# A change to a kernel

A Trainium2 kernel in raw Bass. Each change is traced through the code before it is run; then its result is given, and at the end why.

## The inputs

From the reference program:

~~~python
kernel_name = 'mk_xattn_ffn_d2_seqx_r4_0f9454'
~~~

The reference program's inputs, by name, type and shape:

~~~text
x: float32 [1, 2048, 256]
ctx_1024: float32 [1, 1601, 256]
L0_xattn_Wq: float32 [256, 128]
L0_xattn_Wk: float32 [256, 128]
L0_xattn_Wv: float32 [256, 128]
L0_xattn_Wo: float32 [128, 256]
L0_xattn_bo: float32 [256]
L0_xattn_Wfc: float32 [256, 256]
L0_xattn_ln_gamma: float32 [256]
L0_xattn_ln_beta: float32 [256]
L0_ffn_router_w: float32 [8, 256]
L0_ffn_expert_bias: float32 [8]
L0_ffn_w1: float32 [8, 512, 256]
L0_ffn_w3: float32 [8, 512, 256]
L0_ffn_w2: float32 [8, 256, 512]
L0_ffn_sw1: float32 [2, 512, 256]
L0_ffn_sw3: float32 [2, 512, 256]
L0_ffn_sw2: float32 [2, 256, 512]
L1_xattn_Wq_c: float32 [256, 256]
L1_xattn_bq_c: float32 [256]
L1_xattn_Wk_s: float32 [256, 256]
L1_xattn_bk_s: float32 [256]
L1_xattn_Wv_s: float32 [256, 256]
L1_xattn_bv_s: float32 [256]
L1_xattn_Wq_s: float32 [256, 256]
L1_xattn_bq_s: float32 [256]
L1_xattn_Wk_c: float32 [256, 256]
L1_xattn_bk_c: float32 [256]
L1_xattn_Wv_c: float32 [256, 256]
L1_xattn_bv_c: float32 [256]
L1_xattn_Wg: float32 [256, 512]
L1_xattn_bg: float32 [256]
L1_ffn_gate_W: float32 [8, 256]
L1_ffn_expert_W: float32 [8, 256, 256]
L1_ffn_out_W: float32 [256, 256]
~~~

## The kernel

This version passes the check below. Parts that the changes do not touch are left out, as marked.

~~~python
import concourse.bass as bass
from concourse import mybir
from contextlib import ExitStack
F32 = mybir.dt.float32
F32R = mybir.dt.float32r
I32 = mybir.dt.int32
ALU = mybir.AluOpType
ACT = mybir.ActivationFunctionType
AX = mybir.AxisListType.X
ds = bass.ds
P = 128
D = 256
DC = D // P
S = 2048
NT = S // P
# ... lines 16 to 19 left out
E = 8
NSH = 2
F = 512
EPS = 1e-5
BIG = 3.0e38
RT = 256
FULL = 2 * S // RT
HALF = E - 1
NR = FULL + HALF
# ... lines 29 to 33 left out
def build(nc, A, out):
    top = ExitStack()
    with top:
        def sb(ctx, name, shape, dt=F32):
            return ctx.enter_context(nc.sbuf_tensor(name, shape, dt))
# ... lines 39 to 58 left out
        def sems(ctx, names):
            got = [free_sems.pop(0) for _ in names.split()]
            def give_back():
                for s in got:
                    nc.gpsimd.sem_clear(s)
                free_sems.extend(got)
            ctx.callback(give_back)
            return got
        waiting_loads = []
        def start_loads(sp):
            for dst, dram, sem in waiting_loads:
                sp.dma_start(dst, dram.rearrange("(c p) n -> p c n", p=P)).then_inc(sem, 16)
            waiting_loads.clear()
        def request_shared(ctx, tag, e, raw):
            loaded = sems(ctx, f"{tag}ld1 {tag}ld3 {tag}ld2")
            for k, w in enumerate(("w1T", "w3T", "w2T")):
                waiting_loads.append((raw[:, k * DC * F:(k + 1) * DC * F].rearrange("p (c n) -> p c n", n=F if k < 2 else D),
                                      A[w][e], loaded[k]))
            return loaded
        def closing_expert(raw, w_hi, w_lo, XT_hi, XT_lo, w12, pos, rows_out, first_back, second_back, raw_loaded, Wt_hi, Wt_lo):
            tag = "s1"
            NB, FC, TB = S // 512, F // P, 4
            with ExitStack() as ctx:
# ... lines 82 to 86 left out
                (hd, sd, gd, ghi, glo, yd, yf) = sems(ctx, " ".join(tag + s for s in "hd sd gd ghi glo yd yf".split()))
                gathered = sems(ctx, "gathered0 gathered1 gathered2 gathered3")
                (routed_added, stat, inv, normal, turned, t_high, t_low, next_high, next_low) = sems(
# ... lines 90 to 106 left out
                def _(sp):
                    sp.wait_ge(stored_results, 16 * NR)
                    for k, name in enumerate(("L1_xattn_Wq_cT", "L1_xattn_Wk_cT", "L1_xattn_Wv_cT", "L1_xattn_Wq_sT",
                                              "L1_xattn_Wk_sT", "L1_xattn_Wv_sT")):
                        sp.dma_start(raw[:, k * DC * D:(k + 1) * DC * D].rearrange("p (c n) -> p c n", c=DC),
                                     A[name].rearrange("(c p) n -> p c n", p=P)).then_inc(raw_loaded[k], 16)
                @blk.gpsimd
                def _(pool):
# ... lines 115 to 132 left out
                    pool.dma_start(rows_out[(FULL - 1) * RT:FULL * RT, :].rearrange("(t p) d -> p t d", p=P),
                                   raw[:, 0:RT // P * D].rearrange("p (t d) -> p t d", d=D)).then_inc(stored_results, 16)
                    pool.wait_ge(stored_results, 16 * NR)
# ... lines 136 to 142 left out
                def _(act):
# ... lines 144 to 146 left out
                    def hi(b, c):
                        act.wait_ge(gd, b * FC + c + 1)
                        act.activation(g_hi[:, c, :], gate[:, c % 2, :], ACT.Copy).then_inc(ghi, 1)
# ... lines 150 to 157 left out
                    def next_weight(k):
                        act.wait_ge(raw_loaded[k], 16)
                        act.activation(Wt_hi[:, k, :], raw[:, k * DC * D:(k + 1) * DC * D], ACT.Copy).then_inc(next_high, 1)
                    def token_high(b, h):
                        x = slice((b * TB + 2 * h) * P, (b * TB + 2 * h + 2) * P)
                        act.wait_ge(turned, 2 * b + h + 1)
                        act.activation(XT_hi[:, :, x], turning[h].rearrange("p (c n) -> p c n", c=DC),
                                       ACT.Copy).then_inc(t_high, 1)
# ... lines 166 to 182 left out
                def _(dve):
# ... lines 184 to 218 left out
                    def next_weight(k):
                        dve.wait_ge(next_high, k + 1)
                        dve.tensor_tensor(Wt_lo[:, k, :], raw[:, k * DC * D:(k + 1) * DC * D], Wt_hi[:, k, :].bitcast(F32),
                                          ALU.subtract).then_inc(next_low, 1)
                    def token_low(b, h):
                        x = slice((b * TB + 2 * h) * P, (b * TB + 2 * h + 2) * P)
# ... lines 225 to 251 left out
                def _(pe):
                    def hidden(b, c):
# ... lines 254 to 256 left out
                        x = slice(b * 512, (b + 1) * 512)
                        for which in range(2):
                            for k in range(DC):
                                m = mm3(pe, banks[2 * (c % 2) + which][:, :], up(w_hi, which, k, c),
                                        up(w_lo, which, k, c), XT_hi[:, k, x], XT_lo[:, k, x], k == 0, k == DC - 1)
                        m.then_inc(hd, 1)
                    def result(b, c):
# ... lines 264 to 266 left out
                        for t in range(TB):
                            m = mm3(pe, results[t], g_hi[:, c, t * P:(t + 1) * P], g_lo[:, c, t * P:(t + 1) * P],
                                    down(w_hi, c), down(w_lo, c), c == 0 and t % 2 == 0, c == FC - 1 and t % 2 == 1)
# ... lines 270 to 294 left out
        def experts(raw, loads, w_hi, w_lo, XT_hi, XT_lo, Fx, LG, w12, pos, table):
            NB, FC, TB = S // 512, F // P, 4
            W = DC * F * 2 + FC * D
            RB = RT // P
            NL = NCH + 1
            assert FULL == 16 and HALF == 7 and RT == 2 * P and E * RT >= S
            rows_in = nc.dram_tensor("token_rows", (S, D), F32, kind="Internal").ap()
            rows_out = nc.dram_tensor("routed_results", (NCH * P, D), F32, kind="Internal").ap()
            def up(t, par, which, c, m):
                o = which * DC * F + c * F + m * P
                return t[:, par, o:o + P]
            def down(t, par, m):
                o = 2 * DC * F + m * D
                return t[:, par, o:o + D]
            def piece(k):
                return slice(k * DC * F, (k + 1) * DC * F)
            def two(t):
                return t.rearrange("p (c n) -> p c n", c=DC)
            FIRST, FORE, SMALL, REAR, LAST = range(5)
            TRIPLE = (FORE, SMALL, REAR)
            ROUNDS = (HALF - 1) // 2
            def full_of(j):
                return j - (j + 1) // 3
            def is_small(j):
                return j % 3 == 2 and j < NR
            def chunks_of(j):
                return [2 * FULL + (j - 2) // 3] if is_small(j) else [RB * full_of(j) + t for t in range(RB)]
            def chunks_came(j):
                return sum(len(chunks_of(i)) for i in range(j % 2, j + 1, 2))
            def over_slots(eng, body):
                body(FIRST, 0, 0, 0, 0, chunks_came(1))
                with eng.Fori(0, ROUNDS) as k:
                    for u in range(1, 7):
                        body(TRIPLE[(u - 1) % 3], k * 6 + u, u % 2, k * 4 + full_of(u - (u % 3 == 2)), k * 2 + (u - 1) // 3,
                             k * 5 + chunks_came(u + 1))
                for j in range(6 * ROUNDS + 1, NR):
                    body(LAST if j == NR - 1 else TRIPLE[(j - 1) % 3], j, j % 2, full_of(j - is_small(j)), (j - 1) // 3,
                         chunks_came(j + 1))
            with ExitStack() as outer:
                xr = sb(outer, "rxr", [P, 2, RB, D])
                x_hi, x_lo = split_pair(outer, "rx", [P, 2, DC, RT])
                lists = sb(outer, "lists", [P, NL], mybir.dt.uint32)
                (l0, l1, l2, xl0, xl1, td, xhi, xlo, whi, w0, w1, w2) = sems(
# ... lines 338 to 349 stand in the diff
                        pool.wait_ge(td, j + 1)
                    for t, q in enumerate(chunks_of(j)):
                        pool.indirect_dma_start(xr[:, j % 2, t, :], None, rows_in[:, :],
                                                bass.IndirectOffsetOnAxis(ap=lists[:, q:q + 1], axis=0))\
# ... lines 354 to 363 stand in the diff
                    act.activation(x_hi[:, par, :, 0:n], two(bank)[:, :, 0:n], ACT.Copy).then_inc(xhi, 1)
                def rows_low(dve, j, par, bank, n=RT):
                    dve.wait_ge(xhi, j + 1)
                    dve.tensor_tensor(x_lo[:, par, :, 0:n], two(bank)[:, :, 0:n], x_hi[:, par, :, 0:n].bitcast(F32),
                                      ALU.subtract).then_inc(xlo, 1)
                def row_transposes(pe, par, came, bank, n=RT):
                    pe.wait_ge(rows_in_done[par], came * 16)
# ... lines 371 to 374 left out
                    m.then_inc(td, 1)
                with ExitStack() as ctx:
# ... lines 377 to 390 left out
                    hits = xr[:, :, :, :].rearrange("p b t d -> p (b t d)")[:, NI:NI + (NR + HALF) * E]\
                        .rearrange("p (i e) -> p i e", e=E)
                    t3, LG2, oh1, oh2, slot = (sb(ctx, n, [P, NT, E]) for n in ("t3", "LG2", "oh1", "oh2", "slot"))
# ... lines 394 to 401 left out
                    te = sb(ctx, "te", [P, NR + 1])
                    found = sb(ctx, "found", [P, NR + HALF])
# ... lines 404 to 408 left out
                    hot_r = [t[:, 0, 0:NT * P].rearrange("p (i n) -> p i n", n=P) for t in (w_hi, w_lo)]
                    hot_c = [t[:, 0, NT * P:NT * (P + NL)].rearrange("p (i n) -> p i n", n=NL) for t in (w_hi, w_lo)]
                    (s_whi, s_wlo, hd, sd, gd, ghi, glo, yd, yf) = sems(
                        ctx, " ".join("s0" + s for s in "whi wlo hd sd gd ghi glo yd yf".split()))
                    (made, known, whole, ch, counted, ranked, far, near, weighed, placed, tabled, hot0, hot1, listing) = sems(
# ... lines 414 to 426 left out
                    @blk.sync
                    def _(sp):
                        for b in range(NB):
                            sp.dma_start(rows_in[b * 512:(b + 1) * 512, :].rearrange("(i p) d -> p i d", p=P),
                                         Fx[:, b * TB * D:(b + 1) * TB * D].rearrange("p (i d) -> p i d", d=D))\
# ... lines 432 to 438 stand in the diff
                                  channel_multiplier=0).then_inc(made, 1)
                        pool.iota(lim_i.rearrange("p (h e i) -> p h e i", h=2, e=E), pattern=[[-P, 2], [0, E], [RT, E]], base=P,
                                  channel_multiplier=0).then_inc(made, 1)
                        pool.iota(tl_i.rearrange("p (i e) -> p i e", e=E), pattern=[[1, NCH], [0, E]], base=0,
                                  channel_multiplier=0).then_inc(made, 1)
# ... lines 444 to 452 left out
                        pool.memset(te[:, NR:NR + 1], float(E + 1)).then_inc(known, 1)
# ... lines 454 to 464 left out
                    def _(act):
                        for k in range(3):
                            act.wait_ge(loads[k], 16)
                            act.activation(w_hi[:, 1, piece(k)], raw[:, piece(k)], ACT.Copy).then_inc(s_whi, 1)
# ... lines 469 to 472 left out
                        def hi(b, c):
                            act.wait_ge(gd, b * FC + c + 1)
                            act.activation(g_hi[:, c, :], gate[:, c % 2, :], ACT.Copy).then_inc(ghi, 1)
                        for b in range(NB):
                            for c in range(FC):
# ... lines 478 to 487 left out
                                if b == NB - 1 and c:
                                    split_high(act, 0, 0, c - 1)
# ... lines 490 to 492 left out
                    def _(dve):
                        for k in range(3):
                            dve.wait_ge(s_whi, k + 1)
                            dve.tensor_tensor(w_lo[:, 1, piece(k)], raw[:, piece(k)], w_hi[:, 1, piece(k)].bitcast(F32),
# ... lines 497 to 647 left out
                    def _(pe):
                        pe.sem_inc(td, 2)
                        pe.wait_ge(s_wlo, 2)
                        def hidden(b, c):
# ... lines 652 to 654 left out
                            x = slice(b * 512, (b + 1) * 512)
                            for which in range(2):
                                for k in range(DC):
                                    m = mm3(pe, banks[2 * (c % 2) + which][:, :], up(w_hi, 1, which, k, c),
                                            up(w_lo, 1, which, k, c), XT_hi[:, k, x], XT_lo[:, k, x], k == 0, k == DC - 1)
                            m.then_inc(hd, 1)
                        def result(b, c):
# ... lines 662 to 664 left out
                            for t in range(TB):
                                m = mm3(pe, results[t], g_hi[:, c, t * P:(t + 1) * P], g_lo[:, c, t * P:(t + 1) * P],
                                        down(w_hi, 1, c), down(w_lo, 1, c), c == 0 and t % 2 == 0, c == FC - 1 and t % 2 == 1)
# ... lines 668 to 696 left out
                        row_transposes(pe, 0, chunks_came(0), counts)
                        result(NB - 1, FC - 1)
                with ExitStack() as ctx:
                    sil = sb(ctx, "rsil", [P, 2, RT])
                    gate = sb(ctx, "rgate", [P, 2, RT])
# ... lines 702 to 707 stand in the diff
                        ctx, "half_up half_silu half_gated half_turned half_high half_low")
                    tbank, gbank = banks[2], banks[3]
                    half_h = [wide[:, 1024:1536], wide[:, 1536:2048]]
# ... lines 711 to 722 stand in the diff
                        gather(pool, 2)
                        gather(pool, 3)
                        for j in range(NR - 1):
                            n = len(chunks_of(j))
                            first = P * chunks_of(j)[0]
# ... lines 728 to 730 left out
                            if j + 4 < NR:
# ... lines 732 to 735 left out
                    def _(act):
# ... lines 737 to 739 left out
                        def hi(g, c):
                            act.wait_ge(gd, g * FC + c + 1 + 2)
                            act.activation(g_hi[:, c, :], gate[:, c % 2, :], ACT.Copy).then_inc(ghi, 1)
# ... lines 743 to 745 left out
                        def half_highs(s):
                            act.wait_ge(half_turned, s + 1)
                            act.activation(h_hi[:, :], gbank[:, :], ACT.Copy).then_inc(half_high, 1)
                        def results(j, dst, n=RB):
                            act.wait_ge(yd, j + 1)
                            act.wait_ge(ysf, j + 1)
                            act.activation(dst[:, 0:n * D].rearrange("p (t d) -> p t d", d=D),
                                           wide[:, 0:512 * n].rearrange("p (t n) -> p t n", n=512)[:, :, 0:D],
                                           ACT.Copy).then_inc(ye, 1)
                        def last_weight(j, par, n):
                            act.wait_ge(yd, n)
                            split_high(act, j, par, 2)
                        def slot(kind, j, par, g, s, came):
                            nxt = (act, j + 1, 1 - par)
                            if kind == SMALL:
                                rows_high(*nxt, tbank[:, :])
                                split_high(*nxt, 0)
                                split_high(*nxt, 1)
                                half_silus(s)
                                results(j - 1, ys[:, 1 - par, :])
                                last_weight(j + 1, 1 - par, j)
                                return
                            silu(g, 0)
                            if kind in (FORE, LAST):
                                split_high(*nxt, 0)
                                silu(g, 1)
                                hi(g, 0)
                                results(j - 1, ys[:, 1 - par, :])
                                split_high(*nxt, 1)
                                if kind == FORE:
                                    rows_high(*nxt, tbank[:, :], P)
                                silu(g, 2)
                                hi(g, 1)
                                silu(g, 3)
                                hi(g, 2)
                                if kind == LAST:
                                    hi(g, 3)
                                    last_weight(j + 1, 1 - par, j)
                                    results(j, raw)
                                else:
                                    last_weight(j + 1, 1 - par, j)
                                    hi(g, 3)
                                return
                            if kind == REAR:
                                half_highs(s)
                            silu(g, 1)
                            split_high(*nxt, 0)
                            hi(g, 0)
                            rows_high(*nxt, tbank[:, :])
                            silu(g, 2)
                            hi(g, 1)
                            if kind == REAR:
                                results(j - 1, ys[:, 1 - par, :], 1)
                            split_high(*nxt, 1)
                            silu(g, 3)
                            hi(g, 2)
                            if kind == REAR:
                                last_weight(j + 1, 1 - par, j)
                            else:
                                split_high(*nxt, 2)
                            hi(g, 3)
                        over_slots(act, slot)
                    @blk.vector
                    def _(dve):
                        def gated(g, c):
                            dve.wait_ge(glo, g * FC + c + 1)
                            dve.wait_ge(sd, g * FC + c + 1)
                            dve.tensor_tensor(gate[:, c % 2, :], sil[:, c % 2, :], banks[c % 2][:, RT:2 * RT],
                                              ALU.mult).then_inc(gd, 1)
                        def lo(g, c):
                            dve.wait_ge(ghi, g * FC + c + 1)
                            dve.tensor_tensor(g_lo[:, c, :], gate[:, c % 2, :], g_hi[:, c, :].bitcast(F32),
                                              ALU.subtract).then_inc(glo, 1)
                        def half_gates(s):
                            dve.wait_ge(half_silu, s + 1)
                            dve.wait_ge(half_up, s * 2 + 2)
                            dve.tensor_tensor(half_gate[:, :], half_gate[:, :], half_h[1], ALU.mult).then_inc(half_gated, 1)
                        def half_lows(s):
                            dve.wait_ge(half_high, s + 1)
                            dve.tensor_tensor(h_lo[:, :], gbank[:, :], h_hi[:, :].bitcast(F32), ALU.subtract).then_inc(half_low, 1)
                        def slot(kind, j, par, g, s, came):
                            nxt = (dve, j + 1, 1 - par)
                            if kind == SMALL:
                                rows_low(*nxt, tbank[:, :])
                                split_low(*nxt, 0)
                                split_low(*nxt, 1)
                                half_gates(s)
                                split_low(*nxt, 2)
                                return
                            gated(g, 0)
                            if kind in (FORE, LAST):
                                split_low(*nxt, 0)
                                gated(g, 1)
                                lo(g, 0)
                                split_low(*nxt, 1)
                                if kind == FORE:
                                    rows_low(*nxt, tbank[:, :], P)
                                gated(g, 2)
                                lo(g, 1)
                                gated(g, 3)
                                lo(g, 2)
                                if kind == LAST:
                                    lo(g, 3)
                                    split_low(*nxt, 2)
                                else:
                                    split_low(*nxt, 2)
                                    lo(g, 3)
                                return
                            if kind == REAR:
                                half_lows(s)
                            gated(g, 1)
                            split_low(*nxt, 0)
                            lo(g, 0)
                            rows_low(*nxt, tbank[:, :])
                            gated(g, 2)
                            lo(g, 1)
                            split_low(*nxt, 1)
                            gated(g, 3)
                            lo(g, 2)
                            split_low(*nxt, 2)
                            lo(g, 3)
                        over_slots(dve, slot)
                    @blk.tensor
                    def _(pe):
# ... lines 870 to 873 left out
                        def hidden(j, par, g, c):
                            pe.wait_ge(gd, g * FC + c + 1)
                            if c == 0:
                                pe.wait_ge(xlo, j + 1)
                                pe.wait_ge(w0, j + 1)
                            for which in range(2):
                                if c == 0 and which:
                                    pe.wait_ge(w1, j + 1)
                                for k in range(DC):
                                    m = mm3(pe, banks[c % 2][:, which * RT:(which + 1) * RT], up(w_hi, par, which, k, c),
                                            up(w_lo, par, which, k, c), x_hi[:, par, k, :], x_lo[:, par, k, :],
                                            k == 0, k == DC - 1)
                            m.then_inc(hd, 1)
                        def result(j, par, g, c):
                            if c == 0:
                                pe.wait_ge(w2, j + 1)
                                pe.wait_ge(ye, j + 1)
                            pe.wait_ge(glo, g * FC + c + 1 + 2)
                            for t in range(RB):
                                m = mm3(pe, wide[:, 512 * t:512 * t + D], g_hi[:, c, t * P:(t + 1) * P],
                                        g_lo[:, c, t * P:(t + 1) * P], down(w_hi, par, c), down(w_lo, par, c),
# ... lines 895 to 897 left out
                        def half_hidden(j, par, s, which):
                            if which == 0:
                                pe.wait_ge(xlo, j + 1)
                                pe.wait_ge(w0, j + 1)
                                pe.wait_ge(half_gated, s + 1)
                            else:
                                pe.wait_ge(w1, j + 1)
                            for k in range(DC):
                                o = which * DC * F + k * F
                                m = mm3(pe, half_h[which], x_hi[:, par, k, 0:P], x_lo[:, par, k, 0:P], w_hi[:, par, o:o + F],
                                        w_lo[:, par, o:o + F], k == 0, k == DC - 1)
# ... lines 909 to 914 left out
                        def half_result(j, par, s):
                            pe.wait_ge(w2, j + 1)
                            pe.wait_ge(ye, j + 1)
                            pe.wait_ge(half_low, s + 1)
                            for c in range(FC):
                                m = mm3(pe, wide[:, 0:D], h_hi[:, c * P:(c + 1) * P], h_lo[:, c * P:(c + 1) * P],
                                        down(w_hi, par, c), down(w_lo, par, c), c == 0, c == FC - 1)
                            m.then_inc(yd, 1)
                        def slot(kind, j, par, g, s, came):
                            own, ahead = (j, par, g), (j - 1, 1 - par)
                            if kind == SMALL:
                                pe.wait_ge(xlo, j + 1)
                                row_transposes(pe, 1 - par, came, tbank)
                                half_hidden(j, par, s, 0)
                                result(*ahead, g, 0)
                                result(*ahead, g, 1)
                                half_hidden(j, par, s, 1)
                                result(*ahead, g, 2)
                                result(*ahead, g, 3)
                                return
                            hidden(*own, 0)
                            if kind in (FORE, LAST):
                                result(*ahead, g - 1, 2)
                            if kind == REAR:
                                half_turn(s)
                            hidden(*own, 1)
                            if kind in (FORE, LAST):
                                result(*ahead, g - 1, 3)
                            if kind != LAST:
                                row_transposes(pe, 1 - par, came, tbank, P if kind == FORE else RT)
                            hidden(*own, 2)
                            if kind == REAR:
                                half_result(*ahead, s)
                            if kind == LAST:
                                result(*own, 0)
                            hidden(*own, 3)
                            if kind in (FIRST, REAR):
                                result(*own, 0)
                                result(*own, 1)
                            if kind == LAST:
                                for c in range(1, FC):
                                    result(*own, c)
                        over_slots(pe, slot)
            return rows_out
        def first_attention(Q_hi, Q_lo, scale, K_hi, K_lo, V_hi, V_lo, wof, router, wfc, Fx, XT_hi, XT_lo, LG, on_sync):
# ... lines 960 to 964 left out
            with ExitStack() as ctx:
# ... lines 966 to 976 left out
                (s_done, t_done, pv_done, thi, tlo, mx, exp_done, f_act, chain, inv_done) = sems(
                    ctx, " ".join("a0" + s for s in "s t pv thi tlo mx ex fa ch iv".split()))
                (with_beta, summed, cx_high, cx_split, joined, added, stat1, inv1, normal1, scaled, residual, stat2, inv2,
                 normal2, turned, high_done, low_done, logits_done, kept) = sems(
# ... lines 981 to 988 left out
                featured, f_kept = sems(ctx, "featured f_kept")
# ... lines 990 to 1002 left out
                def _(pe):
                    def scores(i, g):
                        x = slice(i * P, (i + 1) * P)
                        keys = slice(512 * g, 512 * g + widths[g])
                        mm3(pe, wide[:, keys], Q_hi[:, 0, x], Q_lo[:, 0, x], K_hi[:, 0, keys], K_lo[:, 0, keys],
                            True, True).then_inc(s_done, 1)
                    def features(n):
                        if n >= 4:
                            pe.wait_ge(f_kept, n - 1)
                        for t in range(2):
                            x = slice((2 * n + t) * P, (2 * n + t + 1) * P)
# ... lines 1014 to 1090 left out
                def _(act):
                    def high(i, g):
                        act.wait_ge(t_done, i * G + g + 1)
                        act.activation(weights(g, 0), transposed(g), ACT.Copy).then_inc(thi, 1)
# ... lines 1095 to 1102 left out
                    def finish(i):
                        act.wait_ge(pv_done, i + 1)
                        act.activation(sum_lo[:, :], ob[:, P:2 * P], ACT.Copy).then_inc(f_act, 1)
# ... lines 1106 to 1113 left out
                    def token_high(j):
                        act.wait_ge(turned, j + 1)
                        act.activation(XT_hi[:, :, j * P:(j + 1) * P], jb[:, D:2 * D].rearrange("p (c n) -> p c n", c=DC),
                                       ACT.Copy).then_inc(high_done, 1)
# ... lines 1118 to 1273 left out
        def cross_phase(raw, raw_loaded, folded_dram, Wt_hi, Wt_lo, K_hi, K_lo, rows_f, scores_f):
# ... lines 1275 to 1281 left out
            with ExitStack() as ctx:
# ... lines 1283 to 1330 left out
                (stat3, inv3, normal3, turned3, t_high3, t_low3) = sems(ctx, "stat3 inv3 normal3 turned3 t_high3 t_low3")
                (unit_done, unit_high, unit_low) = sems(ctx, "unit_done unit_high unit_low")
                q_stored = sems(ctx, "q_stored0 q_stored1 q_stored2 q_stored3")
                q_back = sems(ctx, "q_back0 q_back1 q_back2")
                (rawg_loaded, rt_loaded, folded_loaded) = sems(ctx, "rawg_loaded rt_loaded folded_loaded")
                EW = raw[:, 2048:3072].rearrange("p (e n) -> p e n", e=2)
                (wqs_high, wqs_low, wks_high, wks_low, late_high, late_low) = sems(
                    ctx, "wqs_high wqs_low wks_high wks_low late_high late_low")
                names = "scored turned high low mx exp weighted free chain inv"
                S_ = dict(zip(names.split(), sems(ctx, " ".join("s_" + n for n in names.split()))))
                C_ = dict(zip(names.split(), sems(ctx, " ".join("c_" + n for n in names.split()))))
                (q_done, q_high, q_low) = sems(ctx, "q_done q_high q_low")
                (row_known, tent_step, tent_done, rows_high, rows_split) = sems(
                    ctx, "row_known tent_step tent_done rows_high rows_split")
                (between, copied, mixed, turned, in_high, in_low, gated, biased, squashed, moved, stat, inv, normal, x_turned,
                 x_high, x_low, first_done, first_kept, soft, exped, second_done, added, out_done, stored) = sems(
# ... lines 1347 to 1382 left out
                def _(sp):
                    sp.dma_start(rawg, A["L1_xattn_WgT"].rearrange("(c p) n -> p c n", p=P)).then_inc(rawg_loaded, 16)
                    sp.dma_start(rt_raw[:, :].rearrange("p (c n) -> p c n", c=DC),
                                 A["L1_ffn_gate_WT"].rearrange("(c p) n -> p c n", p=P)).then_inc(rt_loaded, 16)
                    sp.wait_ge(wks_low, 2)
                    sp.dma_start(EW, folded_dram.rearrange("p (e n) -> p e n", e=2)).then_inc(folded_loaded, 16)
                    for j in range(NT + 3):
                        if real(j - 3):
                            i = j - 3
                            sp.wait_ge(out_done, i + 1)
                            sp.dma_start(out[0, i * P:(i + 1) * P, :], X[:, tile(i)]).then_inc(stored, 16)
                    sp.wait_ge(stored, 16 * NT)
# ... lines 1395 to 1635 left out
                def _(act):
                    def unit(u):
# ... lines 1638 to 1648 left out
                        else:
# ... lines 1650 to 1652 left out
                            act.activation(V_hi[:, i:i + 2, :], bank[:, :].rearrange("p (t n) -> p t n", t=2),
                                           ACT.Copy).then_inc(unit_high, 1)
# ... lines 1655 to 1660 left out
                    def token_high(h):
                        act.wait_ge(turned3, h + 1)
                        act.activation(XT_hi[:, :, token_half(h)], turning[h].rearrange("p (c n) -> p c n", c=DC),
                                       ACT.Copy).then_inc(t_high3, 1)
# ... lines 1665 to 1670 left out
                    def high(i, g, sem, nk):
                        act.wait_ge(sem["turned"], i * G + g + 1)
                        act.activation(weights(g, nk, 0), transposed(g, nk), ACT.Copy).then_inc(sem["high"], 1)
# ... lines 1674 to 1687 left out
                    def value_unit(j):
                        w = min(2, NC - 2 * j)
                        act.wait_ge(unit_done, NU + len(KS) + j + 1)
                        act.activation(V_hi[:, 2 * j:2 * j + w, :], v_bank[j % 3][:, 0:w * D].rearrange("p (t n) -> p t n", t=w),
                                       ACT.Copy).then_inc(unit_high, 1)
# ... lines 1693 to 1704 left out
                    def keep_first(i):
# ... lines 1706 to 1708 left out
                        act.activation(first_product[:, i % 2, :], jb[:, 0:D + E], ACT.Copy).then_inc(first_kept, 1)
                    def x_split(i):
# ... lines 1711 to 1713 left out
                        act.activation(xt_hi, two(jb[:, 0:D]), ACT.Copy).then_inc(x_high, 1)
# ... lines 1715 to 1717 left out
                    def gate_high(i):
# ... lines 1719 to 1721 left out
                        act.activation(gin_hi, jb[:, :].rearrange("p (c n) -> p c n", c=2 * DC), ACT.Copy).then_inc(in_high, 1)
# ... lines 1723 to 1725 left out
                    def copy(i):
# ... lines 1727 to 1730 left out
                        act.activation(inter[:, i % 2, :], jb[:, 0:D], ACT.Copy).then_inc(copied, 1)
# ... lines 1732 to 1747 left out
                    act.activation(wqs[0], two(raw[:, 3 * 512:4 * 512]), ACT.Copy).then_inc(wqs_high, 1)
# ... lines 1749 to 1757 left out
                    for i in range(1, nq_s):
# ... lines 1759 to 1766 left out
                        if i in (2, 4):
                            k = i // 2 - 1
                            act.wait_ge(raw_loaded[4 + k], 16)
                            act.activation((wks, wvs)[k][0], two(raw[:, (4 + k) * 512:(5 + k) * 512]), ACT.Copy).then_inc(wks_high, 1)
# ... lines 1771 to 1786 left out
                    for j in range(1, NT + 3):
# ... lines 1788 to 1809 left out
                        if j == 1:
# ... lines 1811 to 1813 left out
                            for hi, src in ((g_hi, rawg), (wa_hi, two(EW[:, 0, :])), (ewb[0], two(EW[:, 1, :])),
                                            (rt_hi, two(rt_raw[:, :]))):
                                act.activation(hi, src, ACT.Copy).then_inc(late_high, 1)
# ... lines 1817 to 1821 left out
                def _(pool):
# ... lines 1823 to 1890 left out
                    def load_query(i):
# ... lines 1892 to 1896 left out
                        slot = flat[:, q_slot_at[i % 3]:q_slot_at[i % 3] + 2 * D]
# ... lines 1898 to 1918 left out
                def _(dve):
# ... lines 1920 to 2064 left out
                    dve.tensor_tensor(wqs[1], two(raw[:, 3 * 512:4 * 512]), wqs[0].bitcast(F32), ALU.subtract).then_inc(wqs_low, 1)
# ... lines 2066 to 2178 left out
        with ExitStack() as ph:
# ... lines 2180 to 2195 left out
            def w0(name):
# ... lines 2197 to 2201 left out
            with ExitStack() as ctx:
                raw = shared_raw[:, 0:2080]
# ... lines 2204 to 2208 left out
                (lda, ldb, ldv, ldf, ldo, made, ident_known, half_known, padded, bo_spread) = sems(
                    ctx, "lda ldb ldv ldf ldo made ident_known half_known padded bo_spread")
                ldx = sems(ctx, "ldx0 ldx1 ldx2 ldx3")
                ldc = sems(ctx, "ldc0 ldc1 ldc2 ldc3")
                (first_high, first_low, second_high, second_low, ctx_high, ctx_low, fold_high, fold_low, folded, fold_kept,
                 fold_stored) = sems(ctx, "first_high first_low second_high second_low ctx_high ctx_low fold_high fold_low "
                                          "folded fold_kept fold_stored")
                (stat, inv, normal_even, normal_odd, turned, t_high, t_low, unit_done, unit_high, unit_low) = sems(
# ... lines 2217 to 2245 left out
                def _(sp):
                    def weight(name, sem):
                        o, kc, n = spec0[name]
                        sp.dma_start(part_of(raw, o, kc, n), A[name].rearrange("(c p) n -> p c n", p=P)).then_inc(sem, 16)
                    def context(b):
                        x = slice(512 * b, min(512 * b + 512, C))
                        sp.dma_start(ctf[:, :, x], A["ctxT"].rearrange("(c p) n -> p c n", p=P)[:, :, x]).then_inc(ldc[b], 16)
# ... lines 2253 to 2262 left out
                    for t, name in ((BO, "L0_xattn_bo"), (BQC, "L1_xattn_bq_c"), (BKS, "L1_xattn_bk_s"),
                                    (BQS, "L1_xattn_bq_s"), (BKC, "L1_xattn_bk_c")):
                        sp.dma_start(t, A[name]).then_inc(ldo, 16)
                    sp.dma_start(fold_raw[:, 0:2 * DC * D].rearrange("p (c n) -> p c n", n=D),
                                 A["expert01"].rearrange("(c p) n -> p c n", p=P)).then_inc(ldf, 16)
                    sp.dma_start(fold_raw[:, 2 * DC * D:3 * DC * D].rearrange("p (c n) -> p c n", n=D),
                                 A["L1_ffn_out_WT"].rearrange("(c p) n -> p c n", p=P)).then_inc(ldf, 16)
                    for t, name in ((GAMMA, "L0_xattn_ln_gamma"), (BETA, "L0_xattn_ln_beta"), (BV_S, "L1_xattn_bv_s"),
                                    (BV_C, "L1_xattn_bv_c"), (BG, "L1_xattn_bg"), (BIASE, "L0_ffn_expert_bias")):
                        sp.dma_start(t, A[name].partition_broadcast(P)).then_inc(ldv, 16)
                    sp.wait_ge(ldv, 16 * 6)
                @blk.scalar
                def _(act):
                    for g in range(4):
                        act.dma_start(X[:, g * 4 * D:(g + 1) * 4 * D].rearrange("p (i d) -> p i d", d=D),
                                      A["x"][0, g * 512:(g + 1) * 512, :].rearrange("(i p) d -> p i d", p=P)).then_inc(ldx[g], 16)
# ... lines 2279 to 2286 left out
                    def context_high(b):
# ... lines 2288 to 2290 left out
                        act.activation(CT_hi[:, :, ctx_cols(b)], ctf[:, :, ctx_cols(b)], ACT.Copy).then_inc(ctx_high, 1)
                    def token_high(g):
                        act.wait_ge(turned, g + 1)
                        act.activation(XT_hi[:, :, 512 * g:512 * g + 512], both(g), ACT.Copy).then_inc(t_high, 1)
                    def high(u):
                        src, hi, _ = unit_parts(u)
                        act.wait_ge(unit_done, u + 1)
                        act.activation(hi, src, ACT.Copy).then_inc(unit_high, 1)
                    def second_weights():
# ... lines 2300 to 2306 left out
                        act.activation(Wb_hi[:, na:nw + 2 * P], raw[:, na:nw + 2 * P], ACT.Copy).then_inc(second_high, 1)
                    act.wait_ge(lda, 16 * 3)
                    act.activation(Wb_hi[:, 0:na], raw[:, 0:na], ACT.Copy).then_inc(first_high, 1)
# ... lines 2310 to 2329 left out
                    act.activation(fold_hi[:, :], fold_raw[:, :], ACT.Copy).then_inc(fold_high, 1)
                    for u in range(6, 10):
                        high(u)
                    for e in range(2):
                        act.wait_ge(folded, e + 1)
                        act.activation(EW[:, e, :], turning[0][e], ACT.Copy).then_inc(fold_kept, 1)
# ... lines 2336 to 2376 left out
                def _(dve):
# ... lines 2378 to 2406 left out
                    dve.tensor_tensor(Wb_lo[:, 0:na], raw[:, 0:na], Wb_hi[:, 0:na].bitcast(F32), ALU.subtract).then_inc(first_low, 1)
# ... lines 2408 to 2498 left out
            loaded = request_shared(ph, "s0", E, shared_raw)
# ... lines 2500 to 2503 left out
            W = DC * F * 2 + F // P * D
            two_experts_hi, two_experts_lo = split_pair(ph, "expert_w", [P, 2 * W])
            w_hi, w_lo = (t[:, :].rearrange("p (b w) -> p b w", b=2) for t in (two_experts_hi, two_experts_lo))
# ... lines 2507 to 2511 left out
            raw_loaded = sems(ph, "wq_c_loaded wk_c_loaded wv_c_loaded wq_s_loaded wk_s_loaded wv_s_loaded")
# ... lines 2513 to 2543 left out
~~~

## The check

Each version is built for the chip and then run in the instruction-level simulator with its race detector on. The run must end, and the outputs must be finite and agree with the reference within bounds. A version can fail by a data race, a semaphore race, a deadlock, NaN or inf, wrong values, a read of memory that it has not written, or a refusal by the build. The simulator fills memory that was never written with NaN and refuses most reads of bytes that still belong to an earlier tile.

## Change 1, to the kernel above

~~~diff
--- before.py
+++ after.py
@@ -338,12 +338,13 @@
                     outer, "r_l0 r_l1 r_l2 r_xl0 r_xl1 r_td r_xhi r_xlo r_whi r_w0 r_w1 r_w2")
                 (listed, rows_stored) = sems(outer, "listed rows_stored")
                 loaded, split_done, rows_in_done = (l0, l1, l2), (w0, w1, w2), (xl0, xl1)
-                def load(sp, j, column):
+                raws = [raw]
+                def load(sp, par, column, split_ahead):
                     e = sp.value_load(table[0:1, column], min_val=0, max_val=E + 1)
                     for k, w in enumerate(("w1T", "w3T", "w2T")):
-                        if j is not None:
-                            sp.wait_ge(split_done[k], j)
-                        sp.dma_start(raw[:, piece(k)].rearrange("p (c n) -> p c n", n=F if k < 2 else D),
+                        if split_ahead is not None:
+                            sp.wait_ge(split_done[k], split_ahead)
+                        sp.dma_start(raws[par][:, piece(k)].rearrange("p (c n) -> p c n", n=F if k < 2 else D),
                                      A[w][ds(e, 1), :, :].rearrange("a (c p) n -> p (a c) n", p=P)).then_inc(loaded[k], 16)
                 def gather(pool, j):
                     if j >= 2:
@@ -354,10 +355,10 @@
                             .then_inc(rows_in_done[j % 2], 16)
                 def split_high(act, j, par, k):
                     act.wait_ge(loaded[k], 16 * (j + 1))
-                    act.activation(w_hi[:, par, piece(k)], raw[:, piece(k)], ACT.Copy).then_inc(whi, 1)
+                    act.activation(w_hi[:, par, piece(k)], raws[par][:, piece(k)], ACT.Copy).then_inc(whi, 1)
                 def split_low(dve, j, par, k):
                     dve.wait_ge(whi, j * 3 + k + 1)
-                    dve.tensor_tensor(w_lo[:, par, piece(k)], raw[:, piece(k)], w_hi[:, par, piece(k)].bitcast(F32),
+                    dve.tensor_tensor(w_lo[:, par, piece(k)], raws[par][:, piece(k)], w_hi[:, par, piece(k)].bitcast(F32),
                                       ALU.subtract).then_inc(split_done[k], 1)
                 def rows_high(act, j, par, bank, n=RT):
                     act.wait_ge(td, j + 1 + 2)
@@ -432,7 +433,7 @@
                               .then_inc(rows_stored, 16)
                         sp.wait_ge(tabled, 1)
                         sp.wait_ge(s_wlo, 3)
-                        load(sp, None, slice(0, 1))
+                        load(sp, 0, slice(0, 1), None)
                     @blk.gpsimd
                     def _(pool):
                         pool.iota(rank_i.rearrange("p (i e) -> p i e", e=E), pattern=[[0, NT], [-1, E]], base=E,
@@ -702,6 +703,7 @@
                     g_hi, g_lo = split_pair(ctx, "rg", [P, FC, RT])
                     ys = sb(ctx, "rys", [P, 2, RB * D])
                     half_gate = sb(ctx, "half_gate", [P, F])
+                    raws.append(sb(ctx, "sraw_odd", [P, W]))
                     h_hi, h_lo = split_pair(ctx, "half_g", [P, F])
                     (hd, sd, gd, ghi, glo, yd, ye, ysf) = sems(ctx, "r_hd r_sd r_gd r_ghi r_glo r_yd r_ye r_ysf")
                     (half_up, half_silu, half_gated, half_turned, half_high, half_low) = sems(
@@ -711,12 +713,13 @@
                     blk = ctx.enter_context(nc.Block())
                     @blk.sync
                     def _(sp):
+                        load(sp, 1, slice(1, 2), None)
                         with sp.Fori(0, ROUNDS) as k:
-                            for u in range(1, 7):
-                                load(sp, k * 6 + u, ds(k * 2 + (FULL + u // 3) if is_small(u) else k * 4 + full_of(u), 1))
-                        for j in range(6 * ROUNDS + 1, NR + 1):
+                            for u in range(2, 8):
+                                load(sp, u % 2, ds(k * 2 + (FULL + u // 3) if is_small(u) else k * 4 + full_of(u), 1), k * 6 + (u - 1))
+                        for j in range(6 * ROUNDS + 2, NR + 1):
                             c = NR if j == NR else FULL + j // 3 if is_small(j) else full_of(j)
-                            load(sp, j, slice(c, c + 1))
+                            load(sp, j % 2, slice(c, c + 1), j - 1)
                     @blk.gpsimd
                     def _(pool):
                         pool.sem_inc(ysf, 2)
~~~

### Trace

1. The diff in order.
 - Hunk 1: `load` takes `par`, `column`, `split_ahead`. It writes `raws[par]`, waits `split_done[k] >= split_ahead` and increments the same `loaded[k]` (l0, l1, l2).
 - Hunk 2: `split_high` and `split_low` read `raws[par]`. Their waits are unchanged.
 - Hunk 3: the first block calls `load(sp, 0, slice(0, 1), None)`.
 - Hunk 4: `raws.append(sb(ctx, "sraw_odd", [P, W]))`, a second staging buffer in the second block's context.
 - Hunk 5: the SP stream issues load 1 without a split wait, then loads 2 to 19 in the loop, then 20 to 23. Load j waits for a split count of j-1.

2. Sizes and indices. S = 2048 and RT = 256 give FULL = 16. HALF = 7, NR = 23, ROUNDS = 3. The loop has u = 2..7 for k = 0..2, so j = 6k+u covers 2..7, 8..13 and 14..19. The tail `range(6 * ROUNDS + 2, NR + 1)` covers 20..23. With load 0 and load 1, each j from 0 to 23 is loaded once. Parity: 6k is even, so `u % 2` is j % 2.

3. Are the table columns right? For full slots, full_of(j) = j - (j+1)//3 and adding 6 adds 4, which matches `k * 4 + full_of(u)`. u = 7 gives 7-2 = 5. For j = 13, 13-4 = 9 = 4+5. For small slots u = 2 and u = 5, the column is FULL + u//3 + 2k; j = 8 gives 16+2 = 18 and FULL + 8//3 = 18. Slot 1 has full_of(1) = 1, matching `slice(1, 2)`. Load 23 uses column NR = 23, where `te[:, NR:NR + 1]` is filled. Columns agree.

4. Is a buffer overwritten before its splits have read it? Load j writes `raws[j % 2]`, last holding load j-2. `split_done[k] >= j-1` means that low splits 0..j-2 of piece k are done, and each low split waits on `whi`, so the high split is done as well. Load 2 waits for 1: split 0 is done. Load 10 waits for 9: splits 0..8. Load 23 waits for 22: splits 0..21, and buffer 1 last held load 21. This reuse is guarded provided that the splits themselves wait for the right data.

5. Parity on the reading side. `split_high(act, 0, 0, c - 1)` in the first block reads raws[0], when the list has one entry. In the second block `nxt = (act, j + 1, 1 - par)`: slot 0 reads raws[1] for load 1, slot 22 reads raws[1] for load 23. `raws` is extended before `blk` is made, so index 1 exists. The names resolve.

6. Does `results(j, raw)` in the LAST slot collide? It writes raw[:, 0:512], which is raws[0], after `yd >= 23`. Load 22 was the last writer of that buffer, and slot 22's PE work waited for w0, w1 and w2 at 23, so splits of load 22 are finished. Load 23 goes to the other buffer. No conflict there.

7. Space. `sraw_odd` adds W = 2*512*2 + 4*256 = 3072 floats, 12,288 bytes per partition. The persistent tensors of the phase are not all printed, so the total cannot be formed. Nothing printed shows that it exceeds the usable space.

8. Now the completion semaphores. Old code: load j waited for `split_done[k] >= j`, and split j-1 had waited for `loaded[k] >= 16*j`. All increments of load j-1 had thus arrived before load j was issued, so at most one load per `loaded[k]` was in flight. Does the new code keep that property?

9. Start of the second block. Load 0 is complete: the first block's ACT stream runs `split_high(act, 0, 0, k)` for k = 0, 1, 2 with `act.wait_ge(loaded[k], 16)`. So loaded[k] = 16. SP then issues load 1, three DMAs with one 16 increment each for l0, l1, l2. It proceeds to load 2, which waits `split_done[k] >= 1`. Split 0 of every piece can already be done, since it belongs to load 0, so this wait does not depend on load 1. Load 2 is issued while load 1 is in flight, and both increment l0.

10. The consumer: `split_high(act, 1, 1, 0)` waits `act.wait_ge(loaded[0], 32)`. The value starts at 16, load 1 brings 16 single increments and load 2 another 16, from engines that finish independently. The value 32 can be reached with, say, 12 from load 1 and 4 from load 2. The Trainium skill's page on DMA bandwidth and descriptors says that completion is not FIFO per issuing engine, and that two DMAs in flight on one semaphore let a wait pass early; it asks for one semaphore per in-flight slot.

11. Could some other line order load 1 before load 2? Between them SP executes `value_load` of the table and the `split_done` waits only. Neither waits for `loaded`. Piece k of load 2 waits for w_k >= 1, which split 0 met. No printed wait closes this. The destinations are different buffers (raws[1] and raws[0]), so nothing about the data orders them either.

12. A middle trip, k = 1, u = 4, j = 10. Load 10 waits for split count 9, i.e. split 8 done, hence loaded >= 144 was seen. Load 9 (to 160) may still be in flight when load 10 (to 176) goes out. Split 9 waits for 160 and can be met by a mixture again. The last: load 23 waits for 22, split 22 waits for 368, with loads 22 and 23 both able to be open. The fault recurs each trip.

13. Contrast inside the code: `gather` also has two buffers, and it increments `rows_in_done[j % 2]`, one semaphore per parity, with a `td` wait before reuse. The weight loads received two buffers but stayed on one semaphore per piece.

14. Consequence. The wait at 32 in split 1 can be met by different increments, which is the semaphore race. The ACT read of raws[1] would be unordered with load 1's write as the data consequence. The ambiguous wait itself comes first and exists already at the first overlap, loads 1 and 2.

15. Weighing. Indices, parity, buffer reuse and the LAST store hold. No deadlock arises, since each SP wait is lower than before. Space is an unformed total and is the smaller risk. The certain fault is `loaded[k]` shared by two in-flight loads. The forecast is a semaphore race on l0 in the second expert block.

Verdict before the run: it fails with a semaphore race (chance of passing: 5 in 100).

### Result

The version failed with a semaphore race.

~~~text
SemaphoreRace: Activation (I-4770) waits for semaphore $173 signal73 >= 32, which can be met by SP (I-4292) (incremented it to 32) and also by SP (I-4326) (incremented it to 48): on hardware the wait may pass after either.
~~~

## Trying a fix

Steps 9 and 10 already found this fault: Activation I-4770 is a split of load 1 waiting for 32, SP I-4292 is load 1, raising signal73 (likely l0) to 32, and SP I-4326 is load 2, raising it to 48. Each parity needs its own three completion semaphores.

~~~diff
--- before.py
+++ after.py
@@ -338,5 +338,5 @@
                     outer, "r_l0 r_l1 r_l2 r_xl0 r_xl1 r_td r_xhi r_xlo r_whi r_w0 r_w1 r_w2")
                 (listed, rows_stored) = sems(outer, "listed rows_stored")
-                loaded, split_done, rows_in_done = (l0, l1, l2), (w0, w1, w2), (xl0, xl1)
+                loaded, split_done, rows_in_done = [(l0, l1, l2)], (w0, w1, w2), (xl0, xl1)
                 raws = [raw]
                 def load(sp, par, column, split_ahead):
@@ -346,5 +346,5 @@
                             sp.wait_ge(split_done[k], split_ahead)
                         sp.dma_start(raws[par][:, piece(k)].rearrange("p (c n) -> p c n", n=F if k < 2 else D),
-                                     A[w][ds(e, 1), :, :].rearrange("a (c p) n -> p (a c) n", p=P)).then_inc(loaded[k], 16)
+                                     A[w][ds(e, 1), :, :].rearrange("a (c p) n -> p (a c) n", p=P)).then_inc(loaded[par][k], 16)
                 def gather(pool, j):
                     if j >= 2:
@@ -355,5 +355,5 @@
                             .then_inc(rows_in_done[j % 2], 16)
                 def split_high(act, j, par, k):
-                    act.wait_ge(loaded[k], 16 * (j + 1))
+                    act.wait_ge(loaded[par][k], 8 * (j - par + 2))
                     act.activation(w_hi[:, par, piece(k)], raws[par][:, piece(k)], ACT.Copy).then_inc(whi, 1)
                 def split_low(dve, j, par, k):
@@ -705,4 +705,5 @@
                     half_gate = sb(ctx, "half_gate", [P, F])
                     raws.append(sb(ctx, "sraw_odd", [P, W]))
+                    loaded.append(sems(ctx, "r_l0_odd r_l1_odd r_l2_odd"))
                     h_hi, h_lo = split_pair(ctx, "half_g", [P, F])
                     (hd, sd, gd, ghi, glo, yd, ye, ysf) = sems(ctx, "r_hd r_sd r_gd r_ghi r_glo r_yd r_ye r_ysf")
~~~

Load j now shares a semaphore only with load j-2, whose splits are finished before `split_done[k] >= j-1` passes. The wait `8 * (j - par + 2)` gives 16 for loads 0 and 1, 32 for 2 and 3, and 192 for 22 and 23. Three more semaphores are taken, in a block whose printed lists are shorter than the first block's, so exhaustion is unlikely. An SP wait on w_k can be overtaken by later DVE increments, but those follow the counted ones. Chance of passing: 88 in 100.

The patched version passed the check.

The pass confirms the trace's fault and the new thresholds; the patched version was not run on a chip. The patch cures the fault: SP still loads ahead into `sraw_odd`, no wait is added, and the price is three more semaphores. The forecast's "only with load j-2" is too narrow: load j shares its semaphore with every load of its parity, and load j-2 is the latest of them before it.

## Why change 1 failed

A wait for a count proves that the DMAs it counts have landed only if every increment that it leaves out is ordered after the wait or after the counted increments. Load 2 was ordered after neither. The Trainium skill's page on DMA bandwidth and descriptors reports a stale read observed on trn2 with two DMAs in flight on one semaphore, so a chip can split stale weights (this kernel: not run). Before the change, load j waited for split j-1, whose high half had counted all of load j-1.

The trace in hindsight. The forecast was right, by the real cause. Steps 8 to 10 decided it and hold. Step 9 partly rested on left-out lines for DVE's split 0. Step 15's l0 is right: it is the message's signal73. The space doubt of step 7 is settled: the patched version keeps `sraw_odd` and passes.

To carry over. When a second buffer lets a DMA be issued one step earlier, check whether the wait that allows it still proves that the previous DMA on the same semaphore has landed; if not, and a consumer waits for the earlier DMA alone, give each in-flight buffer its own semaphore and recount the thresholds per buffer. DMAs whose increments are all counted by one wait may share a semaphore.
